# A change to a kernel

A Trainium2 kernel in raw Bass. Each change is traced through the code before it is run; then its result is given, and at the end why.

## The inputs

From the reference program:

~~~python
kernel_name = 'mk_lm_tower_d1_tok_ids256_r4_664faf'
~~~

The reference program's inputs, by name, type and shape:

~~~text
x: int32 [2, 2048]
L0_tok_emb_2: float32 [125000, 64]
L0_tok_emb_3: float32 [125000, 64]
L0_tok_emb_4: float32 [125000, 64]
L0_attn_Wk1: float32 [64, 64]
L0_attn_bk1: float32 [64]
L0_attn_Wk2: float32 [64, 64]
L0_attn_bk2: float32 [64]
L0_attn_Wq1: float32 [64, 64]
L0_attn_bq1: float32 [64]
L0_attn_Wq2: float32 [64, 64]
L0_attn_bq2: float32 [64]
L0_attn_Wv: float32 [64, 64]
L0_attn_bv: float32 [64]
L0_attn_ln_w: float32 [64]
L0_attn_ln_b: float32 [64]
L0_attn_Wo: float32 [64, 64]
L0_attn_bo: float32 [64]
L0_ffn_w1s: float32 [255, 64]
L0_ffn_b1s: float32 [255]
L0_ffn_w2s: float32 [255, 64, 64]
L0_ffn_b2s: float32 [255, 64]
~~~

## The kernel

This version passes the check below. Parts that the changes do not touch are left out, as marked.

~~~python
from contextlib import ExitStack
import concourse.bass as bass
from concourse import mybir
F32 = mybir.dt.float32
BF16 = mybir.dt.bfloat16
I32 = mybir.dt.int32
ALU = mybir.AluOpType
ACT = mybir.ActivationFunctionType
AXX = mybir.AxisListType.X
P = 128
B, T, D = 2, 2048, 64
K = 64
VOCAB = 125000
PRIME = 31
EPS = 1e-5
NT = B * T // P
TB = T // P
GT = 4
HP = GT // 2
NG = NT // GT
GN = GT * P
HN = HP * P
PAR = 64
NW = 9
GW = 32
TOKEN = 2 * D
PW = 2 * D + 2
CH = 4
NB = 3
S = P // 2
ND = PAR // 2
UNIT = 8
FU = PAR // UNIT
SU = 3
NU = FU + SU + 1
OVP = 72
OVD = OVP // 2
SLOTS = PAR * NT * P
OV0 = PAR * S
FAR = 1 << 16
BEYOND = 1 << 20
TWO_PI = 6.283185
ROUND = 12582912.0
GUESS = 1585597824.0
W01, W23, W45, W7, W6 = 0, 2, 10, 42, 106
NBLK = 170
CLS = 5 * D + GW
COLUMNS = [("ID", P), ("MASK", P), ("IOTA", P), ("FREQ", 1), ("OFF", 1), ("ANGLE", 1), ("ROUND", 1), ("EPS", NG // B * 3 * GT), ("W1", P), ("W2", P),
           ("WV", D), ("WO", D), ("HH", P), ("TREE", P), ("CLASS", P), ("B1", 1), ("B2K", 1), ("B2Q", 1), ("BNODE", 1),
           ("LNW", 1), ("LNB", 1), ("BV", D), ("BO", D), ("MEANROW", P), ("TURN", 1), ("KEEP", 1), ("LEAST", 1), ("LATER1", 1), ("LATER2", 1),
           ("SEL", 5 * P), ("TOKEN", NT), ("RANK", OVP)]
C = {}
C_ALL = 0
# ... lines 54 to 56 left out
def summed(g):
    return GT - (g * GT + GT) // TB + g * GT // TB
class Chain:
    def __init__(self, eng, sem):
        self.eng, self.sem, self.n = eng, sem, 0
    def put(self, ins):
        self.n += 1
        ins.then_inc(self.sem, 1)
    def settle(self):
        self.eng.wait_ge(self.sem, self.n)
def build(nc, x, emb2, emb3, emb4, small, nodes, paths, turns, out):
    with ExitStack() as ctx:
        def sb(name, shape, dt=F32):
            return ctx.enter_context(nc.sbuf_tensor(name, shape, dt))
        def psum(name, shape):
            return ctx.enter_context(nc.psum_tensor(name, shape, F32))
        def sem(name):
            return ctx.enter_context(nc.semaphore(name))
        def sems(names):
            return [sem(n) for n in names.split()]
        xq0 = psum("xq0", [P, 512])
        hs0 = psum("hs0", [P, 512])
# ... lines 79 to 82 left out
        cw = sb("cw", [P, C_ALL])
        def const(name, rows=P, n=None):
            return cw[0:rows, C[name]:C[name] + (n or dict(COLUMNS)[name])]
        ident, mask, iota = const("ID"), const("MASK"), const("IOTA")
# ... lines 87 to 116 left out
        xov = sb("xov", [P, OVD, PW])
# ... lines 118 to 122 left out
        bits = sb("bits", [P, HN], BF16)
        h2 = pay[:, :, D:TOKEN]
        one = sb("one", [P, NT, PAR], BF16)
        lsum = sb("lsum", [P, PAR], BF16)
        lpart = sb("lpart", [P, PAR], BF16)
        row0 = sb("row0", [P, GT])
        idx1 = sb("idx1", [P, NT], I32)
        wf = sb("wf", [P, NBLK, D])
        path = sb("path", [D + 1, PAR, GW])
        xs = pages[:, 0:ND * PW].rearrange("p (a w) -> p a w", w=PW)
        spare = pages[:, ND * PW:]
        xo = spare[:, 0:4 * PW].rearrange("p (n w) -> p n w", n=4)
        yo = spare[:, 4 * PW:4 * PW + 4 * D].rearrange("p (n d) -> p n d", n=4)
        yTs = spare[:, 1024:1024 + 2 * P]
        vq = sb("vq", [P, OVD])
        wov = sb("wov", [P, SU, UNIT, CLS])
        wlast = att[:].rearrange("p (m d) -> p m d", m=UNIT)
        plast = sb("plast", [D + 1, 2, UNIT, GW])
        x1 = feat[:].rearrange("p a b s -> p (a b s)")[:, 0:NB * 4 * P].rearrange("p (b t s) -> p b t s", b=NB, t=4)
        xb = sb("xb", [P, NB, 4, P])
# ... lines 143 to 147 left out
        zT = scratch[:].rearrange("p (b c s) -> p b c s", b=2, c=5)
        roi = sb("roi", [P, ND], I32)
        rot = sb("rot", [P, CH])
        iov = sb("iov", [P, OVD], I32)
        io4 = sb("io4", [P, 4], I32)
        onesf = sb("onesf", [P, PAR])
        cnt, oca, ocb, oce, occ, exc, cu, cv = (sb(n, [PAR, 1]) for n in ("cnt", "oca", "ocb", "oce", "occ", "exc", "cu", "cv"))
        ge1, page1 = (sb(n, [PAR, OVP]) for n in ("ge1", "page1"))
        ub, vb = (sb(n, [PAR, P]) for n in ("ub", "vb"))
        rowf = sb("rowf", [P, OVD])
        valid = sb("valid", [P, OVD])
        ovx = sb("ovx", [P, OVD], I32)
        ovq = sb("ovq", [P, 4], I32)
        pgi = sb("pgi", [1, OVP + 2], I32)
        slots = nc.dram_tensor("slots", (SLOTS, PW), F32, kind="Internal").ap()
        s_ids, s_ident, s_small, s_wf, s_slot0, s_path = sems("s_ids s_ident s_small s_wf s_slot0 s_path")
        s_xs = [sem(f"s_xs{c}") for c in range(ND // CH)]
        g_clear, dv = sems("g_clear dv")
        d_ids, p_ids, d_idx, d_fold, p_fold, d_wvt, p_wp, d_ready = sems("d_ids p_ids d_idx d_fold p_fold d_wvt p_wp d_ready")
        g_emb = [sem(f"g_emb{g}") for g in range(NG)]
        g_scat = [sem(f"g_scat{g}") for g in range(NG)]
        d_ln1, d_phase, d_mask, d_state, d_keep, d_h2, d_xf = sems("d_ln1 d_phase d_mask d_state d_keep d_h2 d_xf")
        d_bits, d_one, d_rank, d_slot, d_count = sems("d_bits d_one d_rank d_slot d_count")
        p_xT, p_q, p_hid, p_sc, p_phk, p_phq, p_inc, p_y, p_wp2 = sems("p_xT p_q p_hid p_sc p_phk p_phq p_inc p_y p_wp2")
        p_kft, p_hT, p_node, p_mis, p_rank = sems("p_kft p_hT p_node p_mis p_rank")
        a_xp, a_xT, a_hid, a_tk, a_tq, a_turn, a_sin, a_kft, a_yT, a_fT, a_pay = sems(
            "a_xp a_xT a_hid a_tk a_tq a_turn a_sin a_kft a_yT a_fT a_pay")
        p_cnt, d_ovc, p_ovi, d_cmp, p_pg, d_pg, d_ovx = sems("p_cnt d_ovc p_ovi d_cmp p_pg d_pg d_ovx")
        g_ovs, g_ovq, g_load, g_xov, g_all, d_xo, d_vq, d_iov = sems("g_ovs g_ovq g_load g_xov g_all d_xo d_vq d_iov")
        s_wov = [sem(f"s_wov{n}") for n in range(SU)]
        s_plast, s_ploop, s_wlast, s_step = sems("s_plast s_ploop s_wlast s_step")
        p_x, a_xb, a_x, p_lg, a_lg, a_act, d_g, a_g16, d_gr, a_gr16, d_gT = sems("p_x a_xb a_x p_lg a_lg a_act d_g a_g16 d_gr a_gr16 d_gT")
        p_g, d_z, p_mm, a_y, p_y2, d_y = sems("p_g d_z p_mm a_y p_y2 d_y")
        d_yo, g_out, g_ov, g_turn, g_step = sems("d_yo g_out g_ov g_turn g_step")
        def bc_mid(ap, shape):
            return ap.unsqueeze(1).to_broadcast(shape)
        def tile(t):
            return slice(t * P, (t + 1) * P)
        def columns(n, count=1):
            return slice(n * S, (n + count) * S)
        def double_rows(u, n):
            return xs[:, 4 * u + n, :] if u < FU else xov[:, 4 * (u - FU) + n, :] if u < NU - 1 else xo[:, n, :]
        def page_path(u, m, looped):
            return path[:, UNIT * u + m, :] if u < FU else wov[0:D + 1, u - FU, m, 5 * D:] if u < NU - 1 else plast[:, looped, m, :]
        def page_weights(u, m, c):
            return (wov[:, u - FU] if u < NU - 1 else wlast)[:, m, c * D:(c + 1) * D]
        def tiles(g):
            return slice(g * GT, (g + 1) * GT)
        def half(h):
            return slice(h * D, (h + 1) * D)
        ids = x.rearrange("b t -> (b t)")
        xps, qps = xq0[:, 0:HN], xq0[:, HN:2 * HN]
# ... lines 200 to 207 left out
        backps = mr[:, 0:4 * D].rearrange("p (j h d) -> p j h d", j=2, h=2)
        ovps = sc[:].rearrange("p a b -> p (a b)")
        rows_out = out.rearrange("b t d -> (b t) d")
        block = ctx.enter_context(nc.Block())
        @block.sync
        def _(sp):
            rows = ids.rearrange("(n p) -> n p", p=P)
            sp.dma_start(xi[0:NT, 3:3 + P], rows).then_inc(s_ids, 16)
            sp.dma_start(cw[:, P:C_ALL], small[:, P:C_ALL]).then_inc(s_small, 16)
            flat = slots[0:OV0].rearrange("(q a) d -> q (a d)", q=P)
            quarter = (NBLK + 3) // 4
            width, zero = OV0 // P * PW, wf[:].rearrange("p b d -> p (b d)")[:, NBLK * D - OV0 // P * PW // 2:]
            sp.wait_ge(g_clear, 1)
            for n in range(2):
                w = width // 2
                sp.wait_ge(g_emb[n], 16 * 3 * GT)
                sp.dma_start(flat[:, n * w:(n + 1) * w], zero[:, 0:w]).then_inc(s_slot0, 16)
            for n in range(4):
                b0, b1 = n * quarter, min(NBLK, (n + 1) * quarter)
                sp.wait_ge(g_emb[n + 2], 16 * 3 * GT)
                if n == 2:
                    sp.wait_ge(s_slot0, 32)
                sp.dma_start(wf[:, b0:b1, :].rearrange("p b d -> p (b d)"), nodes[:, b0 * D:b1 * D]).then_inc(s_wf, 16)
            sp.wait_ge(g_emb[6], 16 * 3 * GT)
            sp.dma_start(path[:].rearrange("p a w -> p (a w)"), paths).then_inc(s_path, 16)
            for g in range(NG):
                sp.wait_ge(g_scat[g], 16 * GT)
            first = slots[0:OV0].rearrange("(q a) d -> q a d", q=S)
            for c in range(ND // CH):
                for h in range(2):
                    sp.dma_start(xs[h * S:(h + 1) * S, c * CH:(c + 1) * CH, :],
                                 first[:, h * ND + c * CH:h * ND + (c + 1) * CH, :]).then_inc(s_xs[c], 16)
            sp.wait_ge(d_pg, 1)
            nt = sp.value_load(pgi[0:1, OVP + 1:OVP + 2], min_val=1, max_val=OVD // 4 - SU - 1)
            def classes(first):
                return [sp.value_load(pgi[0:1, bass.ds(first + m, 1)], min_val=0, max_val=PAR - 1) for m in range(UNIT)]
            def weights(c):
                return turns[bass.ds(c * P, P), 0:5 * D]
            def columns_of(c):
                return turns[bass.ds(c * P, D + 1), 5 * D:CLS]
            for u in range(SU):
                for m, c in enumerate(classes(u * UNIT)):
                    sp.dma_start(wov[:, u, m, :], turns[bass.ds(c * P, P), :]).then_inc(s_wov[u], 16)
            last = classes(SU * UNIT)
            for m, c in enumerate(last):
                sp.dma_start(plast[:, 0, m, :], columns_of(c)).then_inc(s_plast, 16)
            for m, c in enumerate(last):
                sp.dma_start(wlast[:, m, :], weights(c)).then_inc(s_wlast, 16)
            with sp.Fori(0, nt) as j:
                later = classes(j * UNIT + (SU + 1) * UNIT)
                sp.wait_ge(p_lg, j + NU)
                sp.sem_inc(s_step, 1)
                for m, c in enumerate(later):
                    sp.dma_start(plast[:, 1, m, :], columns_of(c)).then_inc(s_ploop, 16)
                sp.wait_ge(p_mm, j + NU)
                sp.sem_inc(s_step, 1)
                for m, c in enumerate(later):
                    sp.dma_start(wlast[:, m, :], weights(c)).then_inc(s_wlast, 16)
        @block.gpsimd
        def _(pool):
            pool.memset(wf[:].rearrange("p b d -> p (b d)")[:, NBLK * D - OV0 // P * PW // 2:], 0.0).then_inc(g_clear, 1)
            pool.memset(pay[:, :, TOKEN:PW], 0.0).then_inc(g_clear, 1)
            pool.memset(xov[:, NT:OVD, :], 0.0)
            def gather(g):
                for t in range(g * GT, (g + 1) * GT):
                    for j, table in enumerate((emb2, emb3, emb4)):
                        pool.indirect_dma_start(emb[:, t, j, :], None, table,
                                                bass.IndirectOffsetOnAxis(idx[:, j, t:t + 1], 0)).then_inc(g_emb[g], 16)
            def scatter(g):
                pool.wait_ge(d_slot, g + 1)
                pool.wait_ge(a_pay, g + 1)
                for t in range(g * GT, (g + 1) * GT):
                    pool.indirect_dma_start(slots, bass.IndirectOffsetOnAxis(idx1[:, t:t + 1], 0), pay[:, t, :], None,
                                            bounds_check=SLOTS - 1, oob_is_err=False).then_inc(g_scat[g], 16)
            pool.wait_ge(d_idx, 1)
            for g in range(NG):
                gather(g)
            pool.wait_ge(s_slot0, 32)
            for g in range(NG):
                scatter(g)
            pool.wait_ge(d_ovx, 1)
            for g in range(NG):
                pool.wait_ge(g_scat[g], 16 * GT)
            pool.sem_inc(g_turn, 1)
            for n in range(4 * SU):
                pool.indirect_dma_start(xov[:, n, :].bitcast(I32), None, slots.bitcast(I32), bass.IndirectOffsetOnAxis(ovx[:, n:n + 1], 0),
                                        bounds_check=SLOTS - 1, oob_is_err=False).then_inc(g_ovs, 16)
            pool.wait_ge(d_pg, 1)
            nt = pool.value_load(pgi[0:1, OVP + 1:OVP + 2], min_val=1, max_val=OVD // 4 - SU - 1)
            with pool.Fori(0, nt) as j:
                pool.tensor_copy(ovq[:], ovx[:, bass.ds(j * 4 + 4 * SU, 4)]).then_inc(g_ovq, 1)
                pool.wait_ge(g_ovq, j + 1)
                pool.sem_inc(g_step, 1)
                for n in range(4):
                    pool.indirect_dma_start(xo[:, n, :].bitcast(I32), None, slots.bitcast(I32), bass.IndirectOffsetOnAxis(ovq[:, n:n + 1], 0),
                                            bounds_check=SLOTS - 1, oob_is_err=False).then_inc(g_load, 16)
                pool.wait_ge(g_load, j * 64 + 64)
                pool.tensor_copy(xov[:, bass.ds(j * 4 + 4 * SU, 4), :], xo[:]).then_inc(g_xov, 1)
                pool.wait_ge(g_xov, j + 1)
            pool.sem_inc(g_all, 1)
            def scatter_out(index, rows):
                return pool.indirect_dma_start(rows_out, bass.IndirectOffsetOnAxis(index, 0), rows, None,
                                               bounds_check=B * T - 1, oob_is_err=False)
            for n in range(ND):
                if n % 4 == 0:
                    pool.wait_ge(d_y, n // 4 + 1)
                scatter_out(roi[:, n:n + 1], xs[:, n, D:TOKEN]).then_inc(g_out, 16)
            pool.wait_ge(d_iov, 1)
            for n in range(4 * SU):
                if n % 4 == 0:
                    pool.wait_ge(d_y, FU + n // 4 + 1)
                scatter_out(iov[:, n:n + 1], xov[:, n, D:TOKEN]).then_inc(g_out, 16)
            with pool.Fori(0, nt) as j:
                pool.wait_ge(d_yo, j + 1)
                pool.sem_inc(g_step, 1)
                for n in range(4):
                    scatter_out(io4[:, n:n + 1], yo[:, n, :]).then_inc(g_ov, 16)
                pool.wait_ge(g_ov, j * 64 + 64)
                pool.sem_inc(g_turn, 1)
            pool.wait_ge(g_out, 16 * (ND + 4 * SU))
        @block.scalar
        def _(act):
            act.dma_start(xi[1:NT, 0:3], ids.rearrange("(n p) -> n p", p=P)[0:NT - 1, P - 3:P]).then_inc(s_ids, 16)
            act.dma_start(cw[:, 0:P], small[:, 0:P]).then_inc(s_ident, 16)
            act.wait_ge(s_small, 16)
            def centre(g):
                act.wait_ge(d_ln1, g + 1)
                if g >= 2:
                    act.wait_ge(p_y, g - 1)
                for t in range(GT):
                    ins = act.activation(xp[:, g % 2, t, :], tsum[:, g % 2, t, :], ACT.Identity, bias=nbias[:, t:t + 1], scale=ry[:, t:t + 1])
                ins.then_inc(a_xp, 1)
            def turn_x(g):
                act.wait_ge(p_xT, g + 1)
                act.copy(xT[:, g % 2, :], xps).then_inc(a_xT, 1)
            def hidden(g):
                act.wait_ge(p_hid, g + 1)
                act.activation(hid[:].rearrange("q (a h s) -> q h a s", h=2, s=P), mm[:, :, 0:HN].rearrange("q h (a s) -> q h a s", s=P),
                               ACT.Gelu, bias=const("B1")).then_inc(a_hid, 1)
            def phases(g):
                act.wait_ge(p_phq, g + 1)
                act.activation(ph[:, 1, :], mm[:, 0, :], ACT.Tanh, bias=const("B2Q")).then_inc(a_tq, 1)
                act.wait_ge(p_phk, g + 1)
                act.activation(ph[:, 0, :], mm[:, 1, :], ACT.Tanh, bias=const("B2K")).then_inc(a_tk, 1)
                act.wait_ge(a_tk, g + 1)
                act.wait_ge(a_tq, g + 1)
                act.activation(pu[:].bitcast(I32), ph[:], ACT.Identity, bias=const("OFF"), scale=const("FREQ")).then_inc(a_turn, 1)
            def features(g):
                act.wait_ge(d_phase, g + 1)
                if g >= 2:
                    act.wait_ge(p_y, g - 1)
                act.activation(feat[:, g % 2], pr[:], ACT.Sin, bias=const("ANGLE"), scale=TWO_PI).then_inc(a_sin, 1)
            def turn_k(g):
                act.wait_ge(p_kft, g + 1)
                if g:
                    act.wait_ge(p_inc, g)
                act.copy(kft[:], mm[:, 1, :].rearrange("p (t f) -> p t f", t=GT)).then_inc(a_kft, 1)
            def turn_y(g):
                act.wait_ge(p_y, g + 1)
                if g:
                    act.wait_ge(p_wp2, g)
                act.copy(yT[:], yps).then_inc(a_yT, 1)
            def turn_f(g):
                act.wait_ge(p_hT, g + 1)
                if g:
                    act.wait_ge(p_node, g)
                act.copy(fT[:], hps).then_inc(a_fT, 1)
            def payload(g):
                act.wait_ge(d_xf, g + 1)
                act.wait_ge(g_clear, 2)
                act.copy(pay[:, tiles(g), 0:D], xfin[:]).then_inc(a_pay, 1)
            for k in range(NG + 3):
# ... lines 380 to 394 left out
            def turn_pages(u, j=0):
                act.wait_ge(p_x, j + (u + 1))
                if u >= NB:
                    act.wait_ge(d_z, j * 4 + 4 * (u - NB + 1))
                    act.wait_ge(p_lg, j + (u - NB + 1))
                xT4 = (tp1 if u == 1 else tp)[0:D, :].rearrange("p (a b) -> p a b", a=4)
                act.copy(xb[0:D, u % NB], xT4).then_inc(a_xb, 1)
                return xT4
            def left_half(u, xT4):
                act.copy(x1[0:D, u % NB], xT4)
            def right_half(u, xT4):
                act.copy(x1[D:P, u % NB], xT4).then_inc(a_x, 1)
            def both_halves(u, xT4):
                left_half(u, xT4)
                right_half(u, xT4)
            def gates(u, j=0):
                lg = lgps1 if u == 1 else lgps
                act.wait_ge(p_lg, j + (u + 1))
                if u:
                    act.wait_ge(d_g, j + u)
                act.activation(la[:], lg[:, 0:P], ACT.Abs)
                act.activation(s6[:], lg[:, P:2 * P], ACT.Identity, bias=const("KEEP"), scale=const("TURN")).then_inc(a_lg, 1)
                act.wait_ge(a_lg, j + (u + 1))
                act.activation(ge[:], la[:], ACT.Gelu).then_inc(a_act, 1)
            def split(u, j=0):
                act.wait_ge(d_g, j + (u + 1))
                act.copy(g16[:], g32[:]).then_inc(a_g16, 1)
            def split_rest(u, j=0):
                act.wait_ge(d_gr, j + (u + 1))
                if u:
                    act.wait_ge(d_gT, j + u)
                act.copy(gr16[:], gr32[:]).then_inc(a_gr16, 1)
            def results(u, j=0):
                act.wait_ge(p_mm, j + (u + 1))
                if u:
                    act.wait_ge(p_y2, j + u)
                act.copy(yTs[:], zps).then_inc(a_y, 1)
# ... lines 432 to 462 left out
        def _(pe):
# ... lines 464 to 491 left out
            def ranks(g):
# ... lines 493 to 500 left out
                if g:
                    pe.matmul(rankps, ones64[:], bc_mid(lsum[:], [P, GT, PAR]), start=False, stop=False)
                pe.matmul(rankps, onesb[0:1, :], iotab[:].rearrange("p t c -> p (t c)"), start=False, stop=True).then_inc(p_rank, 1)
            def turn_x(g):
                pe.wait_ge(a_xp, g + 1)
                if g:
                    pe.wait_ge(a_xT, g)
                    pe.wait_ge(d_keep, g)
                for p in range(HP):
                    last = pe.transpose(xps[:, tile(p)], xp[:, g % 2, 2 * p:2 * p + 2, :].rearrange("q t d -> q (t d)"), ident)
                last.then_inc(p_xT, 1)
# ... lines 512 to 531 left out
            def base(g):
                for p in range(HP):
                    last = pe.matmul(qps[:, tile(p)], xT[:, g % 2, tile(p)], wqd[:], start=True, stop=True)
                last.then_inc(p_q, 1)
            def turn_h(g):
                pe.wait_ge(d_xf, g + 1)
                if g:
                    pe.wait_ge(a_fT, g)
                    pe.wait_ge(d_bits, g)
                for p in range(HP):
                    last = pe.transpose(hps[:, tile(p)], xfin[:, 2 * p:2 * p + 2, :].rearrange("q t d -> q (t d)"), ident)
                last.then_inc(p_hT, 1)
# ... lines 544 to 554 left out
            def phases(g):
                pe.wait_ge(a_hid, g + 1)
                pe.matmul(mm[:, 0, :], cw[D:P, C["W2"]:C["W2"] + P], hid[D:P, :], start=True, stop=True).then_inc(p_phq, 1)
                pe.matmul(mm[:, 1, :], const("W2", D), hid[0:D, :], start=True, stop=True).then_inc(p_phk, 1)
            def node_scores(g):
                pe.wait_ge(a_fT, g + 1)
                pe.matmul(nodeps, const("TREE"), fT[:], start=True, stop=True).then_inc(p_node, 1)
            def project(g):
                pe.wait_ge(a_yT, g + 1)
                if g:
                    pe.wait_ge(d_h2, g)
                for p in range(HP):
                    last = pe.matmul(yp[:, 1, p * 2 * P:(p + 1) * 2 * P], yT[:, tile(p)], wpd[:], start=True, stop=True)
                last.then_inc(p_wp2, 1)
            def classes(g):
                pe.wait_ge(d_bits, g + 1)
                if g:
                    pe.wait_ge(d_rank, g)
                for p in range(HP):
                    last = pe.matmul(misps[:, tile(p)], bits[:, tile(p)], claw[:], start=True, stop=True)
                last.then_inc(p_mis, 1)
            def keep_busy(count, bank=mm[:, 0, :]):
                for _ in range(count):
                    pe.matmul(bank, tri64[:], sel[:, 0, 0:4, :].rearrange("p c s -> p (c s)"), start=True, stop=True)
# ... lines 579 to 601 left out
            pe.wait_ge(d_count, NG)
            pe.matmul(sc[0:PAR, 1, 0:1], lsum[:], onesb[:, 0:1], start=True, stop=True).then_inc(p_cnt, 1)
            keep_busy(3)
            pe.wait_ge(d_ovc, 1)
            pe.matmul(sc[0:PAR, 1, 1:2], cw[0:PAR, C["MASK"]:C["MASK"] + PAR], oce[:], start=True, stop=True).then_inc(p_ovi, 1)
            keep_busy(6)
            pe.wait_ge(d_cmp, 1)
            pe.matmul(ovps[0:1, 3 * P + OVP:3 * P + OVP + 1], onesf[0:PAR, 0:1], oce[:], start=True, stop=True)
            pe.matmul(ovps[0:1, 3 * P:3 * P + OVP], cw[0:PAR, C["TOKEN"]:C["TOKEN"] + 1], page1[:], start=True, stop=True)
            pe.matmul(ovps[:, 2 * P:2 * P + OVP], ub[:], page1[:], start=True, stop=True)
            pe.matmul(ovps[:, 0:OVP], vb[:], page1[:], start=True, stop=True).then_inc(p_pg, 1)
            def turn_pages(u, j=0):
                if u >= 2:
                    pe.wait_ge(a_x, j + u)
                if u < FU:
                    pe.wait_ge(s_xs[4 * u // CH], 32)
                elif u < NU - 1:
                    pe.wait_ge(g_ovs, 64 * SU)
                else:
                    pe.wait_ge(d_xo, j + 1)
                    pe.matmul(tp[:, 0:D], ones64[:], tri64[:, 0:D], start=True, stop=True)
                for n in range(4):
                    last = pe.transpose((tp1 if u == 1 else tp)[0:D, tile(n)], double_rows(u, n)[:, 0:D], ident)
                last.then_inc(p_x, 1)
            def node_logits(u, j=0, looped=0):
                lg = lgps1 if u == 1 else lgps
                pe.wait_ge(a_xb, j + (u + 1))
                if u >= 2:
                    pe.wait_ge(a_lg, j + u)
                if FU <= u < NU - 1:
                    pe.wait_ge(s_wov[u - FU], 16 * UNIT)
                elif looped:
                    pe.wait_ge(s_ploop, j * (16 * UNIT))
                elif u == NU - 1:
                    pe.wait_ge(s_plast, 16 * UNIT)
                for s in range(2):
                    for n in range(4):
                        rows = slice(n * GW, (n + 1) * GW)
                        pe.matmul(lg[rows, columns(s)], page_path(u, 2 * n + s, looped), xb[0:D + 1, u % NB, n, columns(s)],
                                  start=True, stop=True, tile_position=(0, n * GW))
                for s in range(2):
                    for n in range(4):
                        rows = slice(n * GW, (n + 1) * GW)
                        last = pe.matmul(lg[rows, columns(2 + s)], page_path(u, 2 * n + s, looped)[:, NW - 1:NW].to_broadcast([D + 1, GW]),
                                         xb[0:D + 1, u % NB, n, columns(s)], start=True, stop=True, tile_position=(0, n * GW))
                last.then_inc(p_lg, 1)
            def spread(u, n, j=0):
                pe.wait_ge(d_gT, j + (u + 1))
                if 4 * u + n > 1:
                    pe.wait_ge(d_z, j * 4 + (4 * u + n - 1))
                for c in range(5):
                    last = pe.matmul(gps[n % 2][:, tile(c)], sel[:, n, c, :], gT[:, u % NB, :], start=True, stop=True)
                last.then_inc(p_g, 1)
            def node_products(u, part, j=0):
# ... lines 656 to 659 left out
                z, last = zT[:, u % 2], None
                def product(h, c, weights, first, count, stop):
                    rows = P if c < 4 else D + NW
                    return pe.matmul(zps[half(h), columns(first - 4 * h, count)], weights[0:rows], z[0:rows, c, columns(first, count)],
                                     start=(c == 0), stop=stop)
# ... lines 665 to 675 left out
                else:
                    if u == NU - 1:
                        pe.wait_ge(s_wlast, j * (16 * UNIT) + 16 * UNIT)
                    for c in range(5):
                        for h in range(2):
# ... lines 681 to 693 left out
            pe.wait_ge(s_path, 16)
            pe.wait_ge(d_pg, 1)
            for u in range(2):
                turn_pages(u)
# ... lines 698 to 717 left out
            with pe.Fori(0, nt) as j:
# ... lines 719 to 724 left out
                for n in range(4):
                    spread(u, n, j + 1)
                pe.wait_ge(s_wlast, j * (16 * UNIT) + 2 * 16 * UNIT)
                pe.matmul(tp[:, 0:D], ones64[:], tri64[:, 0:D], start=True, stop=True)
        @block.vector
        def _(dve):
# ... lines 731 to 764 left out
            settle()
            dve.tensor_scalar(lnb64[:], lnb64[:], 1.0 / D, None, ALU.mult).then_inc(d_fold, 1)
            put(dve.tensor_copy(hcat[:, 0:D], const("HH", D, D)))
            put(dve.tensor_tensor(rtmp[:].rearrange("p a b -> p (a b)")[:, 0:P], mask, ident, ALU.subtract))
# ... lines 769 to 787 left out
            put(dve.tensor_copy(wpd[D:P, P:2 * P], yp[D:P, 1, 0:P]))
            dve.wait_ge(g_clear, 2)
            put(dve.tensor_copy(pay[:, :, TOKEN], const("TOKEN")))
            settle()
            dve.wait_ge(d_wvt, 1)
            dve.sem_inc(d_ready, 1)
            def embed(g):
                t0, par = g * GT, g % 2
                dve.wait_ge(g_emb[g], 16 * 3 * GT)
                if g >= 2:
                    dve.wait_ge(a_xp, g - 1)
# ... lines 799 to 805 left out
            def reduce_phase(g):
                dve.wait_ge(a_turn, g + 1)
                if g:
                    dve.wait_ge(a_sin, g)
                dve.scalar_tensor_tensor(out=pr[:], in0=ph[:], scalar=const("FREQ"), in1=pu[:].bitcast(I32), op0=ALU.mult,
                                         op1=ALU.subtract).then_inc(d_phase, 1)
# ... lines 812 to 826 left out
            def statistics(n, src):
                for t in range(0, GT, 2):
                    put(dve.bn_stats(bn[:, n * GT + t:n * GT + t + 2, :].rearrange("p t k -> p (t k)"),
                                     src[:, t:t + 2, :].rearrange("p t d -> p d t")))
            def layernorms(a, r, f):
# ... lines 832 to 841 left out
                if a >= 1:
                    dve.wait_ge(a_xp, min(a, NG))
                put(dve.tensor_scalar(y.bitcast(I32), v.bitcast(I32), -0.5, GUESS, ALU.mult, ALU.add))
                settle()
# ... lines 846 to 863 left out
                if 0 <= f < NG:
# ... lines 865 to 870 left out
                    settle()
                    dve.tensor_tensor(xfin[:, 0:n, :], xfin[:, 0:n, :], ry[:, c:c + n].unsqueeze(2).to_broadcast([P, n, D]), ALU.mult).then_inc(d_xf, 1)
                if 0 <= r < NG:
                    for t in range(GT):
# ... lines 875 to 881 left out
            def causal(g):
                dve.wait_ge(p_sc, g + 1)
                if g:
                    dve.wait_ge(p_y, g)
                dve.tensor_tensor(pt[:], sc[:], bc_mid(mask, [P, GT, P]), ALU.mult).then_inc(d_mask, 1)
            def keep(g):
                dve.wait_ge(p_q, g + 1)
                dve.scalar_tensor_tensor(out=h2[:, tiles(g), :], in0=tsum[:, g % 2], scalar=0.25, in1=qps.rearrange("p (t d) -> p t d", t=GT),
                                         op0=ALU.mult, op1=ALU.add).then_inc(d_keep, 1)
# ... lines 891 to 902 left out
            def choices(g):
                dve.wait_ge(p_node, g + 1)
                if g:
                    dve.wait_ge(p_mis, g)
                dve.tensor_scalar(bits[:], nodeps, const("BNODE"), 0.0, ALU.add, ALU.is_gt).then_inc(d_bits, 1)
            def member(g):
                dve.wait_ge(p_mis, g + 1)
                dve.tensor_single_scalar(one[:, tiles(g), :].rearrange("p t c -> p (t c)"), misps, 0.0, op=ALU.is_equal).then_inc(d_one, 1)
            for k in range(NG + 4):
# ... lines 912 to 931 left out
                if 0 <= k - 4 < NG:
                    place(k - 4)
            dve.wait_ge(p_cnt, 1)
            put(dve.tensor_copy(onesb[:], ident))
            put(dve.tensor_copy(cnt[:], sc[0:PAR, 1, 0:1]))
# ... lines 937 to 939 left out
            settle()
            dve.tensor_scalar(oce[:], ocb[:], -ROUND, 0.0, ALU.add, ALU.max).then_inc(d_ovc, 1)
            dve.wait_ge(p_ovi, 1)
            put(dve.tensor_copy(occ[:], sc[0:PAR, 1, 1:2]))
            dve.wait_ge(d_ovc, 1)
            put(dve.tensor_tensor(exc[:], sc[0:PAR, 1, 1:2], oce[:], ALU.subtract))
            settle()
            put(dve.tensor_scalar(ge1[:], iota[0:PAR, 0:OVP], exc[:], None, ALU.is_ge))
            put(dve.scalar_tensor_tensor(out=cu[:], in0=exc[:], scalar=-float(OV0), in1=cw[0:PAR, C["TOKEN"]:C["TOKEN"] + 1],
                                         op0=ALU.mult, op1=ALU.add))
            put(dve.scalar_tensor_tensor(out=cv[:], in0=exc[:], scalar=float(S), in1=cnt[:], op0=ALU.mult, op1=ALU.add))
            settle()
            put(dve.scalar_tensor_tensor(out=page1[:], in0=iota[0:PAR, 0:OVP], scalar=occ[:], in1=ge1[:],
                                         op0=ALU.is_lt, op1=ALU.mult))
            put(dve.tensor_scalar(ub[:], iota[0:PAR, :], 0.0, cu[:], ALU.mult, ALU.add))
            put(dve.tensor_scalar(vb[:], iota[0:PAR, :], 0.0, cv[:], ALU.mult, ALU.add))
            settle()
            dve.memset(ovx[:], BEYOND).then_inc(d_cmp, 1)
            dve.wait_ge(p_pg, 1)
            dve.wait_ge(d_cmp, 1)
            rank1 = const("RANK")
            for h in range(2):
                rows = half(h)
                mine = lambda ap: ap[rows, h:h + OVP - 1:2]
                put(dve.tensor_tensor(valid[rows], mine(ovps[:, 0:OVP]), mine(rank1), ALU.is_ge))
                put(dve.scalar_tensor_tensor(out=rowf[rows], in0=mine(rank1), scalar=float(PAR), in1=mine(ovps[:, 2 * P:2 * P + OVP]),
                                             op0=ALU.mult, op1=ALU.add))
            put(dve.tensor_scalar(pgi[0:1, 0:OVP], ovps[0:1, 3 * P:3 * P + OVP], -1.0, 0.0, ALU.add, ALU.max))
            put(dve.tensor_scalar(pgi[0:1, OVP:OVP + 1], ovps[0:1, 3 * P + OVP:3 * P + OVP + 1], float(UNIT - 1 - SU * UNIT), float(UNIT),
                                  ALU.add, ALU.max))
            settle()
            put(dve.scalar_tensor_tensor(out=rowf[:], in0=valid[:], scalar=-float(BEYOND), in1=rowf[:],
                                         op0=ALU.mult, op1=ALU.add))
            dve.tensor_single_scalar(pgi[0:1, OVP + 1:OVP + 2], pgi[0:1, OVP:OVP + 1], 3, op=ALU.logical_shift_right).then_inc(d_pg, 1)
            settle()
            dve.tensor_scalar(ovx[:], rowf[:], float(BEYOND - PAR - 1), None, ALU.add).then_inc(d_ovx, 1)
            def products(u, n, j=0):
                dve.wait_ge(p_g, j * 4 + (4 * u + n + 1))
                dve.wait_ge(a_x, j + (u + 1))
                if n == 0 and u >= 2:
                    dve.wait_ge(p_mm, j + (u - 1))
                z, w = zT[:, u % 2, :, tile(n)], gps[n % 2][:, 0:5 * P].rearrange("p (c s) -> p c s", c=5)
                dve.tensor_tensor(z[:, 0:4, :], w[:, 0:4, :], bc_mid(x1[:, u % NB, n, :], [P, 4, P]), ALU.mult)
                dve.tensor_tensor(z[:, 4, :], w[:, 4, :], xb[:, u % NB, n, :], ALU.mult).then_inc(d_z, 1)
            def tokens(c):
                dve.wait_ge(s_xs[c], 32)
                src = xs[:, c * CH:(c + 1) * CH, TOKEN]
                settle()
                put(dve.tensor_scalar(rot[:], src, 0.0, float(FAR + 1), ALU.is_equal, ALU.mult))
                settle()
                put(dve.scalar_tensor_tensor(out=roi[:, c * CH:(c + 1) * CH], in0=src, scalar=-1.0, in1=rot[:], op0=ALU.add, op1=ALU.add))
            def finish(u, j=0):
                dve.wait_ge(p_y2, j + (u + 1))
                by_half = lambda rows: rows.rearrange("p (h i) d -> p h i d", h=2)
                back = backps.rearrange("p i h d -> p h i d")
                if u == NU - 1:
                    dve.tensor_tensor(by_half(yo[:]), by_half(xov[:, bass.ds(j * 4 + 4 * SU, 4), D:TOKEN]), back, ALU.add).then_inc(d_yo, 1)
                else:
                    h = by_half((xs if u < FU else xov)[:, 4 * (u % FU):4 * (u % FU) + 4, D:TOKEN])
                    dve.tensor_tensor(h, h, back, ALU.add).then_inc(d_y, 1)
            def gates(u, j=0):
                dve.wait_ge(a_act, j + (u + 2))
                if u:
                    dve.wait_ge(a_g16, j + u)
                dve.scalar_tensor_tensor(out=g32[:], in0=s6[:], scalar=const("LEAST"), in1=ge[:], op0=ALU.is_gt,
                                         op1=ALU.mult).then_inc(d_g, 1)
            def gates_rest(u, j=0):
                dve.wait_ge(a_g16, j + (u + 1))
                if u:
                    dve.wait_ge(a_gr16, j + u)
                dve.scalar_tensor_tensor(out=gr32[:], in0=g16[:], scalar=const("LATER1"), in1=g32[:], op0=ALU.mult,
                                         op1=ALU.add).then_inc(d_gr, 1)
            def gates_last(u, j=0):
                dve.wait_ge(a_gr16, j + (u + 1))
                if u >= NB:
                    dve.wait_ge(p_g, j * 4 + 4 * (u - NB + 1))
                dve.scalar_tensor_tensor(out=gT[:, u % NB, :], in0=gr16[:], scalar=const("LATER2"), in1=gr32[:], op0=ALU.mult,
                                         op1=ALU.add).then_inc(d_gT, 1)
# ... lines 1018 to 1021 left out
            for n in range(4 * NU):
# ... lines 1023 to 1027 left out
                    (gates, gates_rest, gates_last)[n](1)
                if n % 4 == 0 and 2 <= u + 1 < NU:
                    gates_rest(u + 1)
                if n % 4 == 1 and 2 <= u + 1 < NU:
                    gates_last(u + 1)
                if n % 4 == 1 and u >= 2:
                    finish(u - 2)
                if n % 4 == 3 and u + 2 < NU:
                    gates(u + 2)
                if n == 18:
                    dve.wait_ge(g_all, 1)
                    dve.wait_ge(g_ovs, 64 * SU)
                    dve.tensor_copy(xo[:], xov[:, 4 * SU:4 * SU + 4, :]).then_inc(d_xo, 1)
                    dve.scalar_tensor_tensor(out=vq[:], in0=xov[:, :, TOKEN], scalar=-float(FAR + 1), in1=valid[:],
                                             op0=ALU.add, op1=ALU.mult).then_inc(d_vq, 1)
                    dve.wait_ge(d_vq, 1)
                    dve.tensor_scalar(iov[:], vq[:], float(FAR), None, ALU.add).then_inc(d_iov, 1)
            finish(NU - 2)
            dve.wait_ge(d_iov, 1)
            nt = dve.value_load(pgi[0:1, OVP + 1:OVP + 2], min_val=1, max_val=OVD // 4 - SU - 1)
            with dve.Fori(0, nt) as j:
                u = NU - 1
                dve.wait_ge(p_x, j + NU)
                dve.tensor_copy(xo[:], xov[:, bass.ds(j * 4 + 4 * SU + 4, 4), :]).then_inc(d_xo, 1)
                dve.wait_ge(g_turn, j + 1)
                dve.tensor_copy(io4[:], iov[:, bass.ds(j * 4 + 4 * SU, 4)])
                finish(u, j)
                dve.wait_ge(p_g, j * 4 + 4 * NU)
                gates(u, j + 1)
                gates_rest(u, j + 1)
                gates_last(u, j + 1)
                for n in range(4):
                    products(u, n, j + 1)
def CLASS_OF(np):
    k = np.arange(PAR)
    return 2 * (k % ND) + k // ND
def lay_out_small(np, w):
    a = np.zeros((P, C_ALL), np.float32)
    r = np.arange(P)
    a[:, C["ID"]:C["ID"] + P] = r[:, None] == r[None]
    a[:, C["MASK"]:C["MASK"] + P] = r[:, None] <= r[None]
    a[:, C["IOTA"]:C["IOTA"] + P] = r[None]
    a[:, C["FREQ"]] = 2.0 ** (r % K // 16) / 2
    a[:, C["ROUND"]] = ROUND
# ... lines 1072 to 1074 left out
    eps[:, :, 0], eps[:, :, 2] = 16 * EPS, EPS
    eps[:, :, 1] = EPS * K * (1 + r[:, None, None] + P * np.arange(TB).reshape(TB // GT, GT))
    a[:, C["EPS"]:C["EPS"] + 3 * TB] = eps.reshape(P, 3 * TB)
    sel = a[:, C["SEL"]:C["SEL"] + 5 * P].reshape(P, 5, P)
# ... lines 1079 to 1097 left out
        half = slice(n * D, (n + 1) * D)
# ... lines 1099 to 1120 left out
    for c0, upper, count in ((W01, 0, 2), (W23, 2, 8), (W45, 4, 32)):
# ... lines 1122 to 1134 left out
def lay_out_paths(np, w1s, b1s):
    a = np.zeros((D + 1, PAR, GW), np.float32)
    p = np.arange(PAR)
    nodes = [(1 << level) - 1 + (p >> (6 - level)) for level in range(6)] + [127 + 2 * p, 128 + 2 * p, 63 + p]
    for part in range(3):
        for n, node in enumerate(nodes):
            a[:D, :, part * NW + n] = w1s[node].T
            a[D, :, part * NW + n] = b1s[node]
    return a.reshape(D + 1, PAR * GW)
def lay_out_turns(np, nodes, paths):
    nodes, paths = nodes.reshape(P, NBLK, D), paths.reshape(D + 1, PAR, GW)
    p = CLASS_OF(np)
    a = np.zeros((PAR, P, CLS), np.float32)
    for c, blk in enumerate((W01 + (p >> 5), W23 + (p >> 3), W45 + (p >> 1), W7 + p, W6 + p)):
        a[:, :, c * D:(c + 1) * D] = nodes[:, blk].transpose(1, 0, 2)
    a[:, :D + 1, 5 * D:] = paths[:, p].transpose(1, 0, 2)
    return a.reshape(PAR * P, CLS)
def kernel(**inputs):
# ... lines 1153 to 1165 left out
    args = [nc.dram_tensor(n, a.shape, mybir.dt.from_np(a.dtype), kind="ExternalInput").ap() for n, a in arrays.items()]
    out = nc.dram_tensor("out", (B, T, D), F32, kind="ExternalOutput").ap()
# ... lines 1168 to 1170 left out
~~~

## The check

Each version is built for the chip and then run in the instruction-level simulator with its race detector on. The run must end, and the outputs must be finite and agree with the reference within bounds. A version can fail by a data race, a semaphore race, a deadlock, NaN or inf, wrong values, a read of memory that it has not written, or a refusal by the build. The simulator fills memory that was never written with NaN and refuses most reads of bytes that still belong to an earlier tile.

## Change 1, to the kernel above

~~~diff
--- before.py
+++ after.py
@@ -37,8 +37,8 @@
 OVD = OVP // 2
 SLOTS = PAR * NT * P
 OV0 = PAR * S
+CLEAR = 3
 FAR = 1 << 16
-BEYOND = 1 << 20
 TWO_PI = 6.283185
 ROUND = 12582912.0
 GUESS = 1585597824.0
@@ -154,11 +154,11 @@
         cnt, oca, ocb, oce, occ, exc, cu, cv = (sb(n, [PAR, 1]) for n in ("cnt", "oca", "ocb", "oce", "occ", "exc", "cu", "cv"))
         ge1, page1 = (sb(n, [PAR, OVP]) for n in ("ge1", "page1"))
         ub, vb = (sb(n, [PAR, P]) for n in ("ub", "vb"))
-        rowf = sb("rowf", [P, OVD])
+        rowf = sb("rowf", [1, OVP])
         valid = sb("valid", [P, OVD])
-        ovx = sb("ovx", [P, OVD], I32)
-        ovq = sb("ovq", [P, 4], I32)
+        held = sb("held", [P, OVD], I32)
         pgi = sb("pgi", [1, OVP + 2], I32)
+        pgs = sb("pgs", [1, OVP], I32)
         slots = nc.dram_tensor("slots", (SLOTS, PW), F32, kind="Internal").ap()
         s_ids, s_ident, s_small, s_wf, s_slot0, s_path = sems("s_ids s_ident s_small s_wf s_slot0 s_path")
         s_xs = [sem(f"s_xs{c}") for c in range(ND // CH)]
@@ -172,8 +172,9 @@
         p_kft, p_hT, p_node, p_mis, p_rank = sems("p_kft p_hT p_node p_mis p_rank")
         a_xp, a_xT, a_hid, a_tk, a_tq, a_turn, a_sin, a_kft, a_yT, a_fT, a_pay = sems(
             "a_xp a_xT a_hid a_tk a_tq a_turn a_sin a_kft a_yT a_fT a_pay")
-        p_cnt, d_ovc, p_ovi, d_cmp, p_pg, d_pg, d_ovx = sems("p_cnt d_ovc p_ovi d_cmp p_pg d_pg d_ovx")
-        g_ovs, g_ovq, g_load, g_xov, g_all, d_xo, d_vq, d_iov = sems("g_ovs g_ovq g_load g_xov g_all d_xo d_vq d_iov")
+        p_cnt, d_ovc, p_ovi, d_cmp, p_pg, d_pg, d_rows = sems("p_cnt d_ovc p_ovi d_cmp p_pg d_pg d_rows")
+        s_turn, s_every, d_xo, d_iov = sems("s_turn s_every d_xo d_iov")
+        s_more = [sem(f"s_more{n}") for n in range(SU)]
         s_wov = [sem(f"s_wov{n}") for n in range(SU)]
         s_plast, s_ploop, s_wlast, s_step = sems("s_plast s_ploop s_wlast s_step")
         p_x, a_xb, a_x, p_lg, a_lg, a_act, d_g, a_g16, d_gr, a_gr16, d_gT = sems("p_x a_xb a_x p_lg a_lg a_act d_g a_g16 d_gr a_gr16 d_gT")
@@ -214,19 +215,19 @@
             rows = ids.rearrange("(n p) -> n p", p=P)
             sp.dma_start(xi[0:NT, 3:3 + P], rows).then_inc(s_ids, 16)
             sp.dma_start(cw[:, P:C_ALL], small[:, P:C_ALL]).then_inc(s_small, 16)
-            flat = slots[0:OV0].rearrange("(q a) d -> q (a d)", q=P)
+            flat = slots[0:CLEAR * OV0].rearrange("(q a) d -> q (a d)", q=P)
             quarter = (NBLK + 3) // 4
-            width, zero = OV0 // P * PW, wf[:].rearrange("p b d -> p (b d)")[:, NBLK * D - OV0 // P * PW // 2:]
+            width, zero = CLEAR * OV0 // P * PW, wf[:].rearrange("p b d -> p (b d)")[:, NBLK * D - OV0 // P * PW // 2:]
             sp.wait_ge(g_clear, 1)
-            for n in range(2):
-                w = width // 2
-                sp.wait_ge(g_emb[n], 16 * 3 * GT)
+            for n in range(2 * CLEAR):
+                w = width // (2 * CLEAR)
+                sp.wait_ge(g_emb[n // 2], 16 * 3 * GT)
                 sp.dma_start(flat[:, n * w:(n + 1) * w], zero[:, 0:w]).then_inc(s_slot0, 16)
             for n in range(4):
                 b0, b1 = n * quarter, min(NBLK, (n + 1) * quarter)
-                sp.wait_ge(g_emb[n + 2], 16 * 3 * GT)
+                sp.wait_ge(g_emb[n + CLEAR], 16 * 3 * GT)
                 if n == 2:
-                    sp.wait_ge(s_slot0, 32)
+                    sp.wait_ge(s_slot0, 32 * CLEAR)
                 sp.dma_start(wf[:, b0:b1, :].rearrange("p b d -> p (b d)"), nodes[:, b0 * D:b1 * D]).then_inc(s_wf, 16)
             sp.wait_ge(g_emb[6], 16 * 3 * GT)
             sp.dma_start(path[:].rearrange("p a w -> p (a w)"), paths).then_inc(s_path, 16)
@@ -239,8 +240,24 @@
                                  first[:, h * ND + c * CH:h * ND + (c + 1) * CH, :]).then_inc(s_xs[c], 16)
             sp.wait_ge(d_pg, 1)
             nt = sp.value_load(pgi[0:1, OVP + 1:OVP + 2], min_val=1, max_val=OVD // 4 - SU - 1)
+            def starts(first):
+                return nc.values_load_multi_w_load_instructions(pgs[0:1, bass.ds(first, UNIT)], [mybir.EngineType.SP], min_val=0,
+                                                                max_val=SLOTS - OV0 + PAR - 1)[1]
+            def page_rows(start):
+                return slots[bass.ds(start, S, step=PAR), :]
+            for u in range(SU):
+                for m, start in enumerate(starts(u * UNIT)):
+                    sp.dma_start(xov[half(m % 2), 4 * u + m // 2, :], page_rows(start)).then_inc(s_more[u], 16)
+            with sp.Fori(0, nt) as j:
+                for m, start in enumerate(starts(j * UNIT + SU * UNIT)):
+                    sp.dma_start(xov[half(m % 2), bass.ds(j * 4 + (4 * SU + m // 2), 1), :],
+                                 page_rows(start).unsqueeze(1)).then_inc(s_turn, 16)
+                sp.wait_ge(s_turn, j * (16 * UNIT) + 16 * UNIT)
+                sp.sem_inc(s_step, 1)
+            sp.sem_inc(s_every, 1)
             def classes(first):
-                return [sp.value_load(pgi[0:1, bass.ds(first + m, 1)], min_val=0, max_val=PAR - 1) for m in range(UNIT)]
+                return nc.values_load_multi_w_load_instructions(pgi[0:1, bass.ds(first, UNIT)], [mybir.EngineType.SP], min_val=0,
+                                                                max_val=PAR - 1)[1]
             def weights(c):
                 return turns[bass.ds(c * P, P), 0:5 * D]
             def columns_of(c):
@@ -267,7 +284,7 @@
         def _(pool):
             pool.memset(wf[:].rearrange("p b d -> p (b d)")[:, NBLK * D - OV0 // P * PW // 2:], 0.0).then_inc(g_clear, 1)
             pool.memset(pay[:, :, TOKEN:PW], 0.0).then_inc(g_clear, 1)
-            pool.memset(xov[:, NT:OVD, :], 0.0)
+            pool.memset(xov[:, NT:OVD, :], 0.0).then_inc(g_clear, 1)
             def gather(g):
                 for t in range(g * GT, (g + 1) * GT):
                     for j, table in enumerate((emb2, emb3, emb4)):
@@ -282,29 +299,14 @@
             pool.wait_ge(d_idx, 1)
             for g in range(NG):
                 gather(g)
-            pool.wait_ge(s_slot0, 32)
+            pool.wait_ge(s_slot0, 32 * CLEAR)
             for g in range(NG):
                 scatter(g)
-            pool.wait_ge(d_ovx, 1)
             for g in range(NG):
                 pool.wait_ge(g_scat[g], 16 * GT)
             pool.sem_inc(g_turn, 1)
-            for n in range(4 * SU):
-                pool.indirect_dma_start(xov[:, n, :].bitcast(I32), None, slots.bitcast(I32), bass.IndirectOffsetOnAxis(ovx[:, n:n + 1], 0),
-                                        bounds_check=SLOTS - 1, oob_is_err=False).then_inc(g_ovs, 16)
             pool.wait_ge(d_pg, 1)
             nt = pool.value_load(pgi[0:1, OVP + 1:OVP + 2], min_val=1, max_val=OVD // 4 - SU - 1)
-            with pool.Fori(0, nt) as j:
-                pool.tensor_copy(ovq[:], ovx[:, bass.ds(j * 4 + 4 * SU, 4)]).then_inc(g_ovq, 1)
-                pool.wait_ge(g_ovq, j + 1)
-                pool.sem_inc(g_step, 1)
-                for n in range(4):
-                    pool.indirect_dma_start(xo[:, n, :].bitcast(I32), None, slots.bitcast(I32), bass.IndirectOffsetOnAxis(ovq[:, n:n + 1], 0),
-                                            bounds_check=SLOTS - 1, oob_is_err=False).then_inc(g_load, 16)
-                pool.wait_ge(g_load, j * 64 + 64)
-                pool.tensor_copy(xov[:, bass.ds(j * 4 + 4 * SU, 4), :], xo[:]).then_inc(g_xov, 1)
-                pool.wait_ge(g_xov, j + 1)
-            pool.sem_inc(g_all, 1)
             def scatter_out(index, rows):
                 return pool.indirect_dma_start(rows_out, bass.IndirectOffsetOnAxis(index, 0), rows, None,
                                                bounds_check=B * T - 1, oob_is_err=False)
@@ -616,7 +618,7 @@
                 if u < FU:
                     pe.wait_ge(s_xs[4 * u // CH], 32)
                 elif u < NU - 1:
-                    pe.wait_ge(g_ovs, 64 * SU)
+                    pe.wait_ge(d_rows, u - FU + 1)
                 else:
                     pe.wait_ge(d_xo, j + 1)
                     pe.matmul(tp[:, 0:D], ones64[:], tri64[:, 0:D], start=True, stop=True)
@@ -954,25 +956,25 @@
             put(dve.tensor_scalar(ub[:], iota[0:PAR, :], 0.0, cu[:], ALU.mult, ALU.add))
             put(dve.tensor_scalar(vb[:], iota[0:PAR, :], 0.0, cv[:], ALU.mult, ALU.add))
             settle()
-            dve.memset(ovx[:], BEYOND).then_inc(d_cmp, 1)
+            dve.sem_inc(d_cmp, 1)
             dve.wait_ge(p_pg, 1)
-            dve.wait_ge(d_cmp, 1)
             rank1 = const("RANK")
+            put(dve.scalar_tensor_tensor(out=rowf[:], in0=rank1[0:1], scalar=float(PAR), in1=ovps[0:1, 2 * P:2 * P + OVP],
+                                         op0=ALU.mult, op1=ALU.add))
+            put(dve.tensor_scalar(pgi[0:1, 0:OVP], ovps[0:1, 3 * P:3 * P + OVP], -1.0, 0.0, ALU.add, ALU.max))
+            put(dve.tensor_scalar(pgi[0:1, OVP:OVP + 1], ovps[0:1, 3 * P + OVP:3 * P + OVP + 1], float(UNIT - 1 - SU * UNIT), float(UNIT),
+                                  ALU.add, ALU.max))
+            settle()
+            put(dve.tensor_single_scalar(rowf[:], rowf[:], -float(PAR + 1), op=ALU.add))
+            settle()
+            put(dve.scalar_tensor_tensor(out=pgs[:], in0=ovps[0:1, 3 * P:3 * P + OVP], scalar=0.0, in1=rowf[:], op0=ALU.is_gt, op1=ALU.mult))
             for h in range(2):
                 rows = half(h)
                 mine = lambda ap: ap[rows, h:h + OVP - 1:2]
                 put(dve.tensor_tensor(valid[rows], mine(ovps[:, 0:OVP]), mine(rank1), ALU.is_ge))
-                put(dve.scalar_tensor_tensor(out=rowf[rows], in0=mine(rank1), scalar=float(PAR), in1=mine(ovps[:, 2 * P:2 * P + OVP]),
-                                             op0=ALU.mult, op1=ALU.add))
-            put(dve.tensor_scalar(pgi[0:1, 0:OVP], ovps[0:1, 3 * P:3 * P + OVP], -1.0, 0.0, ALU.add, ALU.max))
-            put(dve.tensor_scalar(pgi[0:1, OVP:OVP + 1], ovps[0:1, 3 * P + OVP:3 * P + OVP + 1], float(UNIT - 1 - SU * UNIT), float(UNIT),
-                                  ALU.add, ALU.max))
-            settle()
-            put(dve.scalar_tensor_tensor(out=rowf[:], in0=valid[:], scalar=-float(BEYOND), in1=rowf[:],
-                                         op0=ALU.mult, op1=ALU.add))
+            settle()
             dve.tensor_single_scalar(pgi[0:1, OVP + 1:OVP + 2], pgi[0:1, OVP:OVP + 1], 3, op=ALU.logical_shift_right).then_inc(d_pg, 1)
-            settle()
-            dve.tensor_scalar(ovx[:], rowf[:], float(BEYOND - PAR - 1), None, ALU.add).then_inc(d_ovx, 1)
+            put(dve.tensor_scalar(held[:], valid[:], -1.0, None, ALU.mult))
             def products(u, n, j=0):
                 dve.wait_ge(p_g, j * 4 + (4 * u + n + 1))
                 dve.wait_ge(a_x, j + (u + 1))
@@ -988,6 +990,10 @@
                 put(dve.tensor_scalar(rot[:], src, 0.0, float(FAR + 1), ALU.is_equal, ALU.mult))
                 settle()
                 put(dve.scalar_tensor_tensor(out=roi[:, c * CH:(c + 1) * CH], in0=src, scalar=-1.0, in1=rot[:], op0=ALU.add, op1=ALU.add))
+            def tokens_alone(rows, doubles):
+                count = 4
+                return dve.tensor_tensor(rows.bitcast(I32), xov[:, doubles, :].bitcast(I32),
+                                         held[:, doubles].unsqueeze(2).to_broadcast([P, count, PW]), ALU.bitwise_and)
             def finish(u, j=0):
                 dve.wait_ge(p_y2, j + (u + 1))
                 by_half = lambda rows: rows.rearrange("p (h i) d -> p h i d", h=2)
@@ -1034,13 +1040,18 @@
                     finish(u - 2)
                 if n % 4 == 3 and u + 2 < NU:
                     gates(u + 2)
+                if n in (14, 16, 18):
+                    dve.wait_ge(s_more[n // 2 - 7], 16 * UNIT)
+                    tokens_alone(xov[:, 2 * n - 28:2 * n - 24, :], slice(2 * n - 28, 2 * n - 24)).then_inc(d_rows, 1)
                 if n == 18:
-                    dve.wait_ge(g_all, 1)
-                    dve.wait_ge(g_ovs, 64 * SU)
-                    dve.tensor_copy(xo[:], xov[:, 4 * SU:4 * SU + 4, :]).then_inc(d_xo, 1)
-                    dve.scalar_tensor_tensor(out=vq[:], in0=xov[:, :, TOKEN], scalar=-float(FAR + 1), in1=valid[:],
-                                             op0=ALU.add, op1=ALU.mult).then_inc(d_vq, 1)
-                    dve.wait_ge(d_vq, 1)
+                    dve.wait_ge(s_every, 1)
+                    dve.wait_ge(g_clear, 3)
+                    tokens_alone(xo[:], slice(4 * SU, 4 * SU + 4)).then_inc(d_xo, 1)
+                    dve.wait_ge(d_rows, SU)
+                    put(dve.tensor_tensor(vq[:].bitcast(I32), xov[:, :, TOKEN].bitcast(I32), held[:], ALU.bitwise_and))
+                    settle()
+                    put(dve.scalar_tensor_tensor(out=vq[:], in0=vq[:], scalar=-float(FAR + 1), in1=valid[:], op0=ALU.add, op1=ALU.mult))
+                    settle()
                     dve.tensor_scalar(iov[:], vq[:], float(FAR), None, ALU.add).then_inc(d_iov, 1)
             finish(NU - 2)
             dve.wait_ge(d_iov, 1)
@@ -1048,7 +1059,7 @@
             with dve.Fori(0, nt) as j:
                 u = NU - 1
                 dve.wait_ge(p_x, j + NU)
-                dve.tensor_copy(xo[:], xov[:, bass.ds(j * 4 + 4 * SU + 4, 4), :]).then_inc(d_xo, 1)
+                tokens_alone(xo[:], bass.ds(j * 4 + 4 * SU + 4, 4)).then_inc(d_xo, 1)
                 dve.wait_ge(g_turn, j + 1)
                 dve.tensor_copy(io4[:], iov[:, bass.ds(j * 4 + 4 * SU, 4)])
                 finish(u, j)
~~~

### Trace

1. The hunks, in order.
- Constants: `CLEAR = 3` is added and `BEYOND` is removed.
- Buffers: `rowf` becomes [1, 72]. `held` [P, 36] I32 and `pgs` [1, 72] I32 are new. `ovx` and `ovq` go.
- Semaphores: `d_ovx g_ovs g_ovq g_load g_xov g_all d_vq` go. `d_rows s_turn s_every s_more[3]` come.
- SP: the clear of `slots` grows to 3*OV0 rows, and direct DMAs load `xov`, in three units and a `Fori`. `classes` uses a multi-load.
- Pool: the third memset increments `g_clear`. The `ovx` gathers and their loop are removed, and the wait on `s_slot0` becomes 96.
- PE: `turn_pages` waits on `d_rows`.
- DVE: page starts go to `pgs`, `held` = -valid, and `tokens_alone` masks by AND. `vq` is rebuilt, and the loop fills `xo` through the mask.

2. Clear. OV0 = 64*64 = 4096, so 12288 rows are cleared, 96 per partition line. `width` = 96*130 = 12480 and w = 12480/6 = 2080. The zero region of `wf` starts at 10880 - 2080 = 8800 and has 2080 columns, so `zero[:, 0:w]` fits exactly. Six DMAs give `s_slot0` = 96 = 32*CLEAR.
Can a `wf` load overwrite the zeros early? Load n=2 covers columns 5504 to 8256 and n=3 covers 8256 to 10880. The wait for 96 stands before n=2, which closes it. `g_emb[n + CLEAR]` ends at index 6 < 8. Pool waits for 96 before the first scatter, so clears precede scatters.

3. Page starts. `cu` = class+1 - 4096*exc. The old index was rank1*64 + cu - 65, and the new `rowf` is the same sum on partition 0. `pgs` multiplies by (class sum > 0), so an unused page gives start 0. The largest start is 262144 - 4096 + 63, and its last row is start + 63*64 = 262143, inside SLOTS. `page_rows` steps PAR over S rows, the same 64 rows that partitions of a half took before. Does partition 0 of `RANK` hold both parities of pages? The column's layout is in a left-out part of `lay_out_small`; the old code read only even pages there, so this stays unproved, though nothing printed contradicts it.

4. Order of the DVE writes. `rowf` is written, settled, added to, settled, then used for `pgs`. `valid` follows, then `settle()`, then `d_pg`. SP waits `d_pg` before any load of `pgs` or `pgi`. All reads of `ovps` finish before `d_pg`, on which PE waits before `turn_pages`, so the PSUM bank is free by then. `dve.sem_inc(d_cmp, 1)` follows a `settle()`, so `ub`, `vb` and `page1` have completed.

5. `held` is put after `d_pg` and has no settle beside it. Is it complete at n = 14? `roi` must be ready before `finish(0)` at n = 9, since Pool scatters on `d_y`. That needs `tokens(0)`, whose `settle()` covers every earlier put. Its call site is left out, but the output path requires it before n = 14. The values are 0 or -1 in I32, hence all bits clear or all set. AND works on raw bits on the Vector engine, as the Trainium skill's page on DVE scalar operands and raw-bit mode states.

6. SP writes to `xov`. Units 0 to 2 write doubles 0 to 11 with eight DMAs each, so `s_more[u]` reaches 128 = 16*UNIT. In the loop j=0 writes 12 to 15, and j=4, the last possible, writes 28 to 31. Each trip waits for j*128 + 128, the full count. Is there a clash with `pool.memset(xov[:, NT:OVD, :])`? That covers 32 to 35, disjoint. If `pay` shares `xov` (its line is left out), SP has already waited for all `g_scat`, so the scatters have read it.
The destination [64, 1, 130] matches the unsqueezed source, and partitions stay in dim 0.

7. Readers. DVE at n = 14, 16 and 18 computes slices 0:4, 4:8 and 8:12 and waits on `s_more[0..2]`. `d_rows` reaches 3. PE for u = 8, 9 and 10 waits for 1, 2 and 3. At n = 18 DVE waits `s_every` and `g_clear` 3, so doubles 12 to 35 are ordered. The loop reads `j*4 + 16`; with nt = 5 the last is 32 to 35, cleared by the memset. `g_clear` rises through three Pool memsets, and the waits on 1 and 2 still cover the first two.

8. Deadlock? SP's new page loads wait on `d_pg`, `g_scat` and its own DMAs. DVE at n = 14 waits for SP alone; unit 8 is masked there while u = 3 is being processed, well ahead of its use. SP reaches the `wov` loads after the page loop without needing PE. Pool's removed waits have their increments removed too. No cycle appears. `g_turn` keeps its first increment.

9. `vq`: the AND gives 0 for invalid slots even on stale bits; `(vq - 65537) * valid + 65536` gives token-1 or 65536. The latter exceeds B*T-1 = 4095 and is skipped. Puts and settles separate the three operations, and `d_rows` is waited on before the unmasked column is read.

10. Unwritten DRAM. Does a page load read rows that nobody wrote? The clear reaches ranks 0 to 191 of each class. A class with more than 192 tokens, not a multiple of 64, has a last page with never-written rows, and these are now read by a float32 DMA, where the old code skipped them. `tokens_alone` clears their bits before PE or `xb` sees them. In the loop, though, `finish(u, j)` adds the unmasked `xov[:, ..., D:TOKEN]` into `yo`, so whatever a load brings for such a row in page 24 or later goes into `yo` unmasked. Its index in `io4` is 65536 and it is not written out. The output stays finite; a value on the way might not. Whether any class exceeds 192, three times the mean of 64, depends on inputs not printed.

11. `xo` reuse. The loop rewrites `xo` after `p_x` reaches j+NU, when the transposes of the earlier contents are done. `finish` reads `xov`, whose last writer finished before `s_every`.

12. Weighing. No race, cycle or wrong count was found. The riskiest new access is the direct load of a page with unwritten rows; `ALU.bitwise_and` with `held` closes it for the computation and the OOB index closes it for the output. The remaining exposure is a class beyond 192 tokens, met as NaN in the DMA. The forecast is a pass, with NaN as the chief alternative.

Verdict before the run: it passes the check (chance of passing: 64 in 100).

### Result

The version passed the check.

## Why change 1 passed

A near version produced NaN or inf:

~~~text
NonfiniteError: slots has 7670 nan elements, 92.1875%
~~~

From that version to this one (the hunks that bear on the fault; 2 others are left out):

~~~diff
--- before.py
+++ after.py
@@ -38,4 +38,5 @@
 SLOTS = PAR * NT * P
 OV0 = PAR * S
+CLEAR = 3
 FAR = 1 << 16
 TWO_PI = 6.283185
@@ -215,17 +216,17 @@
             sp.dma_start(xi[0:NT, 3:3 + P], rows).then_inc(s_ids, 16)
             sp.dma_start(cw[:, P:C_ALL], small[:, P:C_ALL]).then_inc(s_small, 16)
-            flat = slots[0:OV0].rearrange("(q a) d -> q (a d)", q=P)
+            flat = slots[0:CLEAR * OV0].rearrange("(q a) d -> q (a d)", q=P)
             quarter = (NBLK + 3) // 4
-            width, zero = OV0 // P * PW, wf[:].rearrange("p b d -> p (b d)")[:, NBLK * D - OV0 // P * PW // 2:]
+            width, zero = CLEAR * OV0 // P * PW, wf[:].rearrange("p b d -> p (b d)")[:, NBLK * D - OV0 // P * PW // 2:]
             sp.wait_ge(g_clear, 1)
-            for n in range(2):
-                w = width // 2
-                sp.wait_ge(g_emb[n], 16 * 3 * GT)
+            for n in range(2 * CLEAR):
+                w = width // (2 * CLEAR)
+                sp.wait_ge(g_emb[n // 2], 16 * 3 * GT)
                 sp.dma_start(flat[:, n * w:(n + 1) * w], zero[:, 0:w]).then_inc(s_slot0, 16)
             for n in range(4):
                 b0, b1 = n * quarter, min(NBLK, (n + 1) * quarter)
-                sp.wait_ge(g_emb[n + 2], 16 * 3 * GT)
+                sp.wait_ge(g_emb[n + CLEAR], 16 * 3 * GT)
                 if n == 2:
-                    sp.wait_ge(s_slot0, 32)
+                    sp.wait_ge(s_slot0, 32 * CLEAR)
                 sp.dma_start(wf[:, b0:b1, :].rearrange("p b d -> p (b d)"), nodes[:, b0 * D:b1 * D]).then_inc(s_wf, 16)
             sp.wait_ge(g_emb[6], 16 * 3 * GT)
@@ -299,5 +300,5 @@
             for g in range(NG):
                 gather(g)
-            pool.wait_ge(s_slot0, 32)
+            pool.wait_ge(s_slot0, 32 * CLEAR)
             for g in range(NG):
                 scatter(g)
@@ -965,5 +966,7 @@
                                   ALU.add, ALU.max))
             settle()
-            put(dve.tensor_scalar(pgs[:], rowf[:], -float(PAR + 1), float(SLOTS - OV0 + PAR - 1), ALU.add, ALU.min))
+            put(dve.tensor_single_scalar(rowf[:], rowf[:], -float(PAR + 1), op=ALU.add))
+            settle()
+            put(dve.scalar_tensor_tensor(out=pgs[:], in0=ovps[0:1, 3 * P:3 * P + OVP], scalar=0.0, in1=rowf[:], op0=ALU.is_gt, op1=ALU.mult))
             for h in range(2):
                 rows = half(h)
~~~

The new direct page loads are where it could most easily have broken. `page_rows` always takes all 64 rows of a page, while the removed gathers skipped invalid rows through `bounds_check`.

The near version cleared only `slots[0:OV0]`, ranks 0 to 63 of each class. Its message counts 7670 NaN elements. A page is 64*130 = 8320 elements and 7670/8320 = 92.1875%, so 59 of 64 rows were never written. Likely this is a partly filled overflow page with five tokens; the message names only `slots`, not the page. The rule comes from the message: the load from `slots` is itself rejected, before `tokens_alone` can clear the bits.

Here `CLEAR * OV0` = 12288 rows are zeroed, ranks 0 to 191, and Pool waits for `32 * CLEAR` before scattering. The `ALU.is_gt` product sends every unused page to start 0, whose rows are all written; the near version only clamped it with `ALU.min`. The `held` mask then keeps rows without a token away from PE and `xb`; in the loop `finish` still adds them unmasked into `yo`, and their index 65536 keeps them out of the output. On a chip the unwritten rows would probably have been masked harmlessly; not run.

The trace in hindsight. Step 10 decided it, asking whether a load reads rows nobody wrote and giving ranks 0 to 191 as cleared. Step 12 is false where it says of the load of unwritten rows: "`ALU.bitwise_and` with `held` closes it for the computation". The near version had that mask and still failed at `slots`; the larger clear and the zero start close it. The result settles step 10's doubt for these inputs: no load met unwritten rows. It supports step 3's reading of `RANK`. Steps 3, 5 and 6 rest on left-out lines, as they say. Step 7 does too, silently: with `nt` below 5, some of doubles 16 to 31 are read without a page load, so it rests on the earlier writes to `pay`, and the line that ties `pay` to `xov` is left out.

To carry over. When a bounds-checked gather becomes a direct load of whole pages, list every row the load can touch and find its writer, since in this check a later mask does not excuse reading unwritten DRAM.
